# Spreading the per-head weight casts and their write-backs to scratch over the first three slabs

A Trainium2 kernel in raw Bass for eight cores, reviewed for correctness before it was run.

## The reference

~~~python
import numpy as np
import jax
import jax.numpy as jnp
def _softmax(x, axis=-1):
    return jax.nn.softmax(x, axis=axis)
def _gelu(x):
    return jax.nn.gelu(x, approximate=True)
def _silu(x):
    return jax.nn.silu(x)
def _sigmoid(x):
    return jax.nn.sigmoid(x)
def _layernorm(x, axis=-1, eps=1e-5):
    m = jnp.mean(x, axis=axis, keepdims=True)
    v = jnp.var(x, axis=axis, keepdims=True)
    return (x - m) / jnp.sqrt(v + eps)
def _scatter_add(tgt, idx, src, axis=0):
    return tgt.at[idx].add(src)
def _segment_sum(src, seg, n):
    return jax.ops.segment_sum(src, seg, n)
kernel_name = 'mk_macaron_d1_jaxref_2048_76a515'
def setup_inputs(seed: int = 0):
    np.random.seed(seed)
    _w = jnp.asarray
    def _L0_attn_setup():
        import jax, jax.numpy as jnp
        import numpy as np
        B, L, D, H = (2, 4096, 2048, 16)
        K = D // H
        V = D // H
        EPS = 1e-05
        def _gla_recurrence(q, k, v, g):
            qs = jnp.moveaxis(q, 1, 0)
            ks = jnp.moveaxis(k, 1, 0)
            vs = jnp.moveaxis(v, 1, 0)
            gs = jnp.moveaxis(g, 1, 0)
            def step(S, inp):
                qt, kt, vt, gt = inp
                S = S * jnp.exp(gt)[..., None] + kt[..., None] * vt[..., None, :]
                yt = jnp.einsum('bhk,bhkv->bhv', qt, S)
                return (S, yt)
            S0 = jnp.zeros((q.shape[0], H, K, V), q.dtype)
            S_final, ys = jax.lax.scan(step, S0, (qs, ks, vs, gs))
            return (jnp.moveaxis(ys, 0, 1), S_final)
        def _layernorm(x, gamma, beta):
            mu = jnp.mean(x, axis=-1, keepdims=True)
            var = jnp.mean(jnp.square(x - mu), axis=-1, keepdims=True)
            return (x - mu) * jax.lax.rsqrt(var + EPS) * gamma + beta
        def _reference_tuple_inner(x, Wq, Wk, Wv, Wg, Wo, gamma, beta):
            b, l, d = x.shape
            q = (x @ Wq.T).reshape(b, l, H, K) * K ** (-0.5)
            k = (x @ Wk.T).reshape(b, l, H, K)
            v = (x @ Wv.T).reshape(b, l, H, V)
            g = jax.nn.log_sigmoid(x @ Wg.T).reshape(b, l, H, K)
            y, final_state = _gla_recurrence(q, k, v, g)
            y = y.reshape(b, l, d)
            o = _layernorm(y, gamma, beta) @ Wo.T
            return (o, final_state)
        key = jax.random.key(seed)
        ks = jax.random.split(key, 7)
        s = D ** (-0.5)
        return {'x': jax.random.normal(ks[0], (B, L, D), jnp.float32), 'Wq': jax.random.normal(ks[1], (D, D), jnp.float32) * s, 'Wk': jax.random.normal(ks[2], (D, D), jnp.float32) * s, 'Wv': jax.random.normal(ks[3], (D, D), jnp.float32) * s, 'Wg': jax.random.normal(ks[4], (D, D), jnp.float32) * s, 'Wo': jax.random.normal(ks[5], (D, D), jnp.float32) * s, 'gamma': jnp.ones((D,), jnp.float32), 'beta': jnp.zeros((D,), jnp.float32)}
    _L0_attn_in = _L0_attn_setup()
    def _L0_ffn_setup():
        import jax, jax.numpy as jnp
        import numpy as np
        from functools import partial
        EPS = 1e-08
        @partial(jax.custom_vjp, nondiff_argnums=(2, 3))
        def ste_quantize(x, scale, clamp_min, clamp_max):
            return jnp.clip(jnp.round(x / scale), clamp_min, clamp_max)
        def _ste_fwd(x, scale, clamp_min, clamp_max):
            return (ste_quantize(x, scale, clamp_min, clamp_max), scale)
        def _ste_bwd(clamp_min, clamp_max, scale, g):
            return (g / scale, jnp.zeros_like(scale))
        ste_quantize.defvjp(_ste_fwd, _ste_bwd)
        key = jax.random.key(seed)
        kx, kw = jax.random.split(key)
        x = jax.random.normal(kx, (4, 4096, 2048), dtype=jnp.float32)
        weight = 0.006 * jax.random.normal(kw, (2048, 2048), dtype=jnp.float32)
        return {'x': x, 'weight': weight}
    _L0_ffn_in = _L0_ffn_setup()
    _d = {
        "L0_attn_x": _L0_attn_in["x"],
        "L0_attn_Wq": _L0_attn_in["Wq"],
        "L0_attn_Wk": _L0_attn_in["Wk"],
        "L0_attn_Wv": _L0_attn_in["Wv"],
        "L0_attn_Wg": _L0_attn_in["Wg"],
        "L0_attn_Wo": _L0_attn_in["Wo"],
        "L0_attn_gamma": _L0_attn_in["gamma"],
        "L0_attn_beta": _L0_attn_in["beta"],
        "L0_ffn_weight": _L0_ffn_in["weight"],
    }
    _x0 = _d["L0_attn_x"]
    _d["L0_attn_x"] = jax.random.normal(jax.random.fold_in(jax.random.key(seed), 1), (16, 2048, 2048), dtype=_x0.dtype)
    del _x0
    return _d
def reference(L0_attn_x, L0_attn_Wq, L0_attn_Wk, L0_attn_Wv, L0_attn_Wg, L0_attn_Wo, L0_attn_gamma, L0_attn_beta, L0_ffn_weight):
    def _L0_attn_ref(x, Wq, Wk, Wv, Wg, Wo, gamma, beta):
        import jax, jax.numpy as jnp
        import numpy as np
        B, L, D, H = (2, 4096, 2048, 16)
        K = D // H
        V = D // H
        EPS = 1e-05
        def _gla_recurrence(q, k, v, g):
            qs = jnp.moveaxis(q, 1, 0)
            ks = jnp.moveaxis(k, 1, 0)
            vs = jnp.moveaxis(v, 1, 0)
            gs = jnp.moveaxis(g, 1, 0)
            def step(S, inp):
                qt, kt, vt, gt = inp
                S = S * jnp.exp(gt)[..., None] + kt[..., None] * vt[..., None, :]
                yt = jnp.einsum('bhk,bhkv->bhv', qt, S)
                return (S, yt)
            S0 = jnp.zeros((q.shape[0], H, K, V), q.dtype)
            S_final, ys = jax.lax.scan(step, S0, (qs, ks, vs, gs))
            return (jnp.moveaxis(ys, 0, 1), S_final)
        def _layernorm(x, gamma, beta):
            mu = jnp.mean(x, axis=-1, keepdims=True)
            var = jnp.mean(jnp.square(x - mu), axis=-1, keepdims=True)
            return (x - mu) * jax.lax.rsqrt(var + EPS) * gamma + beta
        def _reference_tuple_inner(x, Wq, Wk, Wv, Wg, Wo, gamma, beta):
            b, l, d = x.shape
            q = (x @ Wq.T).reshape(b, l, H, K) * K ** (-0.5)
            k = (x @ Wk.T).reshape(b, l, H, K)
            v = (x @ Wv.T).reshape(b, l, H, V)
            g = jax.nn.log_sigmoid(x @ Wg.T).reshape(b, l, H, K)
            y, final_state = _gla_recurrence(q, k, v, g)
            y = y.reshape(b, l, d)
            o = _layernorm(y, gamma, beta) @ Wo.T
            return (o, final_state)
        return _reference_tuple_inner(x, Wq, Wk, Wv, Wg, Wo, gamma, beta)[0]
    def _L0_ffn_ref(x, weight):
        import jax, jax.numpy as jnp
        import numpy as np
        from functools import partial
        EPS = 1e-08
        @partial(jax.custom_vjp, nondiff_argnums=(2, 3))
        def ste_quantize(x, scale, clamp_min, clamp_max):
            return jnp.clip(jnp.round(x / scale), clamp_min, clamp_max)
        def _ste_fwd(x, scale, clamp_min, clamp_max):
            return (ste_quantize(x, scale, clamp_min, clamp_max), scale)
        def _ste_bwd(clamp_min, clamp_max, scale, g):
            return (g / scale, jnp.zeros_like(scale))
        ste_quantize.defvjp(_ste_fwd, _ste_bwd)
        alpha = jnp.maximum(jnp.mean(jnp.abs(weight)), EPS)
        w_q = ste_quantize(weight, alpha, -1.0, 1.0)
        beta = jnp.maximum(jnp.max(jnp.abs(x), axis=-1, keepdims=True) / 127.0, EPS)
        x_q = ste_quantize(x, beta, -127.0, 127.0)
        y = jnp.einsum('bsi,oi->bso', x_q, w_q)
        return y * alpha * beta
    x = L0_attn_x
    x = x + 0.5 * _L0_ffn_ref(_layernorm(x, axis=-1), L0_ffn_weight)
    x = x + _L0_attn_ref(_layernorm(x, axis=-1), L0_attn_Wq, L0_attn_Wk, L0_attn_Wv, L0_attn_Wg, L0_attn_Wo, L0_attn_gamma, L0_attn_beta)
    x = x + 0.5 * _L0_ffn_ref(_layernorm(x, axis=-1), L0_ffn_weight)
    return x
~~~

## The kernel before

This version passed the check below.

Parts that the change does not touch are left out, as marked.

~~~python
import numpy as np
import ml_dtypes
import contextlib
import concourse.bass as bass
import concourse.mybir as mybir
from concourse.bass_utils import run_bass_kernel_spmd
F32 = mybir.dt.float32
F16 = mybir.dt.float16
BF16 = mybir.dt.bfloat16
U16 = mybir.dt.uint16
ALU = mybir.AluOpType
ACTF = mybir.ActivationFunctionType
AX = mybir.AxisListType
D = 2048
NB = 16
H = 16
SEQ = 2
L = 2048
TPS = 4
SLAB = 512
MAGIC = 1536.0
NCORES = 8
class Count:
    def __init__(self, handle, known):
        self.h = handle
        self.n = 0
        self.known = known
        self.at = {}
    def up(self, *name, by=1):
        self.n += by
        self.at[name] = self.n
        return self.h, by
    def note(self, *name):
        self.at[name] = self.n
    def of(self, *name):
        return self.h, max(1, self.known.get(name, 1))
    def own(self):
        return self.h, max(1, self.n)
def emit(SEQ, L, known):
    NSLAB = L // SLAB
    NSL = SEQ * NSLAB
    nc = bass.Bass("TRN2", target_bir_lowering=False)
    dx = nc.dram_tensor("x", [SEQ * L, D], F32, kind="ExternalInput").ap()
    dwh = nc.dram_tensor("wh", [H, 128, NB * 384], F32, kind="ExternalInput").ap()
    dwv = nc.dram_tensor("wv", [4, 128, NB * 512], F32, kind="ExternalInput").ap()
    dwo = nc.dram_tensor("wo", [4, 128, NB * 512], F32, kind="ExternalInput").ap()
    dfw = nc.dram_tensor("fw", [4, 128, NB * 512], F32, kind="ExternalInput").ap()
    dgam = nc.dram_tensor("gamma", [128, NB], F32, kind="ExternalInput").ap()
    dbet = nc.dram_tensor("beta", [128, NB], F32, kind="ExternalInput").ap()
    dident = nc.dram_tensor("ident", [128, 128], BF16, kind="ExternalInput").ap()
    didenh = nc.dram_tensor("idenh", [128, 128], F16, kind="ExternalInput").ap()
    dcaus = nc.dram_tensor("caus", [128, 128], U16, kind="ExternalInput").ap()
    drest = nc.dram_tensor("rest", [128, SLAB], BF16, kind="ExternalInput").ap()
    dout = nc.dram_tensor("out", [SEQ * L, D], F32, kind="ExternalOutput").ap()
    s_h = nc.dram_tensor("s_h", [H, 128, NB * 384], BF16, kind="Internal").ap()
    s_v = nc.dram_tensor("s_v", [4, 128, NB * 512], BF16, kind="Internal").ap()
    s_o = nc.dram_tensor("s_o", [4, 128, NB * 512], BF16, kind="Internal").ap()
    s_f = nc.dram_tensor("s_f", [4, 128, NB * 512], BF16, kind="Internal").ap()
    xrows = dx.rearrange("(n p) d -> n p d", p=128)
    orows = dout.rearrange("(n p) d -> n p d", p=128)
    units = []
    unit_of = {}
    phases = []
    def add_phase(phase, blocks):
        phases.append(phase)
        for b in blocks:
            unit_of[phase, b] = len(units)
            units.append((phase, b))
    add_phase(("P1", 0), range(4))
    add_phase(("V", 0), range(4))
    for g in range(NSL - 1):
        add_phase(("H", g), range(H))
        add_phase(("P1", g + 1), range(4))
        add_phase(("P4", g), range(4))
        add_phase(("V", g + 1), range(4))
        if g + 2 < NSL:
            add_phase(("P5", g), range(4))
    add_phase(("H", NSL - 1), range(H))
    add_phase(("P5", NSL - 2), range(3))
    add_phase(("P4", NSL - 1), range(4))
    add_phase(("P6", NSL - 2), (3,))
    add_phase(("P5", NSL - 1), range(4))
    NU = len(units)
    PLAIN = {"V": (dwv, s_v), "H": (dwh, s_h), "P4": (dwo, s_o)}
    def late(h):
        return 1 if h % 4 == 3 else 0
    def is_cast(n):
        (kind, g), b = units[n]
        return kind in PLAIN and (g == 0 or (kind == "H" and g == late(b) == 1))
    def is_kept(n):
        (kind, g), b = units[n]
        if kind == "P1":
            return g == 0
        if kind == "H":
            return g == late(b)
        return kind in PLAIN and g == 0
    def kept_at(n):
        (kind, g), b = units[n]
        if kind == "H":
            return unit_of[("H", late(b)), b]
        return unit_of[(kind if kind in PLAIN else "P1", 0), b]
    aside = [unit_of[("V", 0), b] for b in (1, 2, 3)]
    turns = [n for n in range(NU) if n not in aside]
    turn_of = {n: i for i, n in enumerate(turns)}
    def ring_before(n):
        i = turn_of[n]
        return turns[i - 3] if i >= 3 else None
    def groups(phase):
        if phase[0] == "H":
            return 48
        if phase[0] == "P6":
            return 4
        return 12 if phase == ("P5", NSL - 2) else 16
    def col(phase, k):
        return 3 if phase[0] == "P6" else k // TPS
    base = {}
    total = 0
    for phase in phases:
        base[phase] = total
        total += groups(phase)
    counts = {}
    with contextlib.ExitStack() as ctx:
        def psum(name, shp, dt):
            return ctx.enter_context(nc.psum_tensor(name, shp, dt))
        def count(name):
            c = Count(ctx.enter_context(nc.semaphore(name)), known.get(name, {}))
            counts[name] = c
            return c
        bottom = (nc.sbuf_base + 63) // 64 * 64
        top = bottom
        def sb(name, cols, dt, width):
            nonlocal top
            t = nc.alloc_sbuf_tensor_at(name, [128, cols], dt, offset=top)
            top += (cols * width + 31) // 32 * 32
            return t
        ring = [sb(f"ring{i}", 8192, BF16, 2) for i in range(3)]
        xT1 = sb("xT1", 8192, BF16, 2)
        res0 = sb("res0", 8192, BF16, 2)
        nb = sb("nb", 8192, BF16, 2)
        stage_at = top
        xT0 = sb("xT0", 8192, BF16, 2)
        vy = sb("vy", 8192, BF16, 2)
        res1 = sb("res1", 8192, BF16, 2)
        S = [sb(f"S{i}", D, BF16, 2) for i in range(2)]
        qp = sb("qp", 8 * 512, BF16, 2)
        kdT = sb("kdT", 8 * 512, BF16, 2)
        Asb = sb("Asb", 8 * 512, BF16, 2)
        kt = [sb(f"kt{i}", 1024, BF16, 2) for i in range(2)]
        qt = sb("qt", 768, BF16, 2)
        kd = [sb(f"kd{i}", 512, BF16, 2) for i in range(2)]
        lsg = sb("lsg", SLAB, F32, 4)
        Cs = sb("Cs", SLAB, F32, 4)
        Dl = sb("Dl", SLAB, F32, 4)
        E1 = sb("E1", SLAB, BF16, 2)
        E2 = sb("E2", SLAB, BF16, 2)
        top = max(top, stage_at + 3 * 32768)
        ost = sb("ost", 4 * 512, F32, 4)
        sm = sb("sm", 20, F32, 4)
        smx = sb("smx", H * 20, F32, 4)
        ident = sb("ident_s", 128, BF16, 2)
        idenh = sb("idenh_s", 128, F16, 2)
        caus = sb("caus_s", 128, U16, 2)
        rest = sb("rest_s", SLAB, BF16, 2)
        gam = sb("gam", NB, F32, 4)
        bet = sb("bet", NB, F32, 4)
        eps5 = sb("eps5", 1, F32, 4)
        epsy = sb("epsy", 1, F32, 4)
        one1 = sb("one1", 1, F32, 4)
        onesf = sb("onesf", 128, F32, 4)
        accw = sb("accw", 16, F32, 4)
        acc1 = sb("acc1", 1, F32, 4)
        alph = sb("alph", 1, F32, 4)
        thrP = sb("thrP", 1, F32, 4)
        KINDS = "ALYC"
        bn = {k: sb(f"bn{k}", 96, F32, 4) for k in KINDS}
        mv = {k: sb(f"mv{k}", 8, F32, 4) for k in KINDS}
        lnv = {k: sb(f"lnv{k}", 4, F32, 4) for k in KINDS}
        rs = {k: sb(f"rs{k}", 4, F32, 4) for k in KINDS}
        mxb = {k: sb(f"mxb{k}", 16, F32, 4) for k in "AC"}
        mnb = {k: sb(f"mnb{k}", 16, F32, 4) for k in "AC"}
        mx4 = {k: sb(f"mx4{k}", 4, F32, 4) for k in "AC"}
        mn4 = {k: sb(f"mn4{k}", 4, F32, 4) for k in "AC"}
        be = {k: sb(f"be{k}", 4, F32, 4) for k in "AC"}
        sf = {k: sb(f"sf{k}", 4, F32, 4) for k in "AC"}
        cb = {k: sb(f"cb{k}", 4, F32, 4) for k in "AC"}
        co = {k: sb(f"co{k}", 4, F32, 4) for k in "AC"}
        cop = sb("cop", 4, F32, 4)
        assert top <= nc.sbuf_usable_end, (top, nc.sbuf_usable_end)
        fw32 = [nc.alloc_sbuf_tensor_at("fw32_0", [128, 8192], F32, offset=bottom + 16384)]
        for u in range(1, 4):
            fw32.append(nc.alloc_sbuf_tensor_at(f"fw32_{u}", [128, 8192], F32,
                                                offset=stage_at + (u - 1) * 32768))
        first_at = stage_at, stage_at + 3 * 16384, stage_at + 4 * 16384
        firsts = [nc.alloc_sbuf_tensor_at(f"first{i}", [128, 8192], BF16, offset=first_at[i]) for i in range(3)]
        xT = [xT0, xT1]
        res = [res0, res1]
        ostb = ost[:].bitcast(BF16)
        pj = [psum(f"pj{i}", [128, 512], F32) for i in range(3)]
        pA = psum("pA", [128, 512], F32)
        pY = psum("pY", [128, 512], F32)
        pP = psum("pP", [128, 512], F32)
        pT = [psum(f"pT{i}", [128, 1024], BF16) for i in range(2)]
        TD, VD, SD = count("TD"), count("VD"), count("SD")
        CL = count("consts_in")
        FL = [count(f"fw_in{i}") for i in range(16)]
        XL = [[count(f"x_in{i}_{t}") for t in range(TPS)] for i in range(2)]
        RL = [count(f"unit_in{i}") for i in range(3)]
        RC = [count(f"unit_cast{i}") for i in range(6)]
        WB = [count(f"unit_out{i}") for i in range(6)]
        OD = [count(f"out_done{i}") for i in range(4)]
        XE = [count(f"x_early{t}") for t in range(TPS)]
        XT = [count(f"turned{t}") for t in range(TPS)]
        KX = [count(f"keys_turned{i}") for i in range(2)]
        def xTof(g):
            return xT[(g + 1) % 2]
        def xs(g, t):
            return res[g % 2][:, t * D:(t + 1) * D]
        def xe(t):
            return (qp, kdT)[t // 2][:, (t % 2) * D:(t % 2 + 1) * D]
        def nbt(t):
            return nb[:, t * D:(t + 1) * D]
        def bank(phase, k):
            return pj[(base[phase] + k) % 3]
        def emptied(phase, k):
            on_act = phase[0] == "V" or (phase[0] == "H" and k % 3 == 0)
            return (SD if on_act else VD).of("ev", phase, k)
        def place(n):
            return 3 + aside.index(n) if n in aside else turn_of[n] % 3
        def buf(n):
            return firsts[aside.index(n)] if n in aside else ring[turn_of[n] % 3]
        def landed(n):
            return (RC if is_cast(n) else RL)[place(n)].of(n)
        def group_before(phase, k):
            if k >= 3:
                return phase, k - 3
            i = phases.index(phase)
            if i == 0:
                return None
            p = phases[i - 1]
            return p, groups(p) + k - 3
        def step_before(g, hg, t):
            if t > 0:
                return g, hg, t - 1
            if hg > 0:
                return g, hg - 1, 3
            return (g - 1, 3, 3) if g > 0 else None
        def first_tile(g, t):
            return g % NSLAB == 0 and t == 0
        def crossed(kind, g):
            return (kind in "AL" and g >= 2) or (kind == "C" and g < NSL - 1)
        def keys_crossed(g):
            return g > 0
        nb_sets = [("A", 0), ("L", 0)]
        for g in range(NSL):
            nb_sets += [("A", g + 1), ("Y", g), ("L", g + 1), ("C", g)]
        nb_sets = [s for s in nb_sets if s[1] < NSL]
        TA = {12: (0, 1), 13: (2, 3), 14: (4, 5), 15: (6, 7)}
        RAW = {1: ("m0", "x0"), 2: ("n0", "m1"), 3: ("x1",), 4: ("n1",), 5: ("m2",), 6: ("x2",), 7: ("n2",),
               8: ("m3",), 9: ("x3",), 10: ("n3",)}
        def turns_of_y(g, k):
            if g + 1 < NSL:
                return (k - 8,) if k >= 8 else ()
            return (2 * k - 16, 2 * k - 15) if k >= 8 else ()
        def nb_read(kind, g, t):
            i = nb_sets.index((kind, g))
            if i == 0:
                return None
            before = nb_sets[i - 1]
            return XT[t].of(*before) if crossed(*before) else TD.of("turn", *before, 7)
        blk = ctx.enter_context(nc.Block())
        @blk.sync
        def _(e):
            for i in range(16):
                u, q = i // 4, i % 4
                cs = slice(q * 2048, (q + 1) * 2048)
                e.dma_start(out=fw32[u][:, cs], in_=dfw[u][:, cs]).then_inc(*FL[i].up(by=16))
            def store(done, t):
                (kind, g), b = done
                e.wait_ge(*VD.of("ev", (kind, g), (0 if kind == "P6" else b * TPS) + t))
                e.dma_start(out=orows[g * TPS + t][:, b * 512:(b + 1) * 512],
                            in_=ost[:, t * 512:(t + 1) * 512]).then_inc(*OD[t].up(g, b, by=16))
            def cross(kind, g, t):
                e.wait_ge(*VD.of("nb", kind, g, t))
                e.dma_start_transpose(out=xTof(g)[:].rearrange("p (ic s) -> p ic s", s=SLAB)
                                      [:, :, t * 128:(t + 1) * 128], in_=nbt(t)
                                      ).then_inc(*XT[t].up(kind, g, by=16))
            def cross_keys(g, h):
                e.wait_ge(*VD.of("kd", g, h))
                e.wait_ge(*(TD.of("kv", g, h // 4 - 2, 3) if h >= 8 else TD.of("kv", g - 1, h // 4 + 2, 3)))
                e.dma_start_transpose(out=kdT[:, (h % 8) * 512:(h % 8 + 1) * 512].rearrange("p (t c) -> p t c", c=128),
                                      in_=kd[h % 2][:]).then_inc(*KX[h % 2].up(g, h, by=16))
            def crossings(done):
                (kind, g), b = done
                if kind == "H" and crossed("A", g + 1) and 6 <= b <= 9 and g + 1 < NSL:
                    cross("A", g + 1, b - 6)
                if kind == "P1" and crossed("L", g) and b == 3:
                    cross("L", g, 0)
                if kind == "P4" and crossed("L", g + 1) and g + 1 < NSL and b == 0:
                    cross("L", g + 1, 1)
                if kind == "P4" and crossed("L", g + 1) and g + 1 < NSL and b == 1:
                    cross("L", g + 1, 2)
                    cross("L", g + 1, 3)
                if kind == "P4" and crossed("C", g) and b == 3:
                    cross("C", g, 0)
                if kind == "V" and g > 0 and b == 0:
                    cross("C", g - 1, 1)
                if kind == "V" and g > 0 and b == 1:
                    cross("C", g - 1, 2)
                    cross("C", g - 1, 3)
            for n in range(NU + 3):
                done = units[n - 3] if n >= 3 else (("none", 0), 0)
                if done[0][0] in ("P5", "P6"):
                    for t in range(3):
                        store(done, t)
                if done[0][0] == "H" and keys_crossed(done[0][1]):
                    cross_keys(done[0][1], done[1])
                if n < NU:
                    (kind, g), b = units[n]
                    cols = NB * (384 if kind == "H" else 512)
                    scratch = PLAIN[kind][1] if kind in PLAIN else s_f
                    if not is_cast(n) and not is_kept(n):
                        before, kept = ring_before(n), kept_at(n)
                        e.wait_ge(*TD.of("unit", before))
                        if is_kept(before):
                            e.wait_ge(*WB[place(before)].of(before))
                        e.wait_ge(*WB[place(kept)].of(kept))
                        e.dma_start(out=buf(n)[:, 0:cols], in_=scratch[b]).then_inc(*RL[place(n)].up(n, by=16))
                    elif is_kept(n):
                        e.wait_ge(*(VD.of("tern", n, 3) if kind == "P1" else RC[place(n)].of(n)))
                        e.dma_start(out=scratch[b], in_=buf(n)[:, 0:cols]).then_inc(*WB[place(n)].up(n, by=16))
                if done[0][0] in ("P5", "P6"):
                    store(done, 3)
                else:
                    crossings(done)
            for t in range(TPS):
                e.wait_ge(*OD[t].of(NSL - 1, 3))
        @blk.gpsimd
        def _(e):
            def load_x(g):
                for t in range(TPS):
                    e.dma_start(out=xs(g, t), in_=xrows[g * TPS + t]).then_inc(*XL[g % 2][t].up(g, by=16))
            load_x(0)
            e.dma_start(out=ident[:], in_=dident).then_inc(*CL.up(by=16))
            e.dma_start(out=idenh[:], in_=didenh).then_inc(*CL.up(by=16))
            e.dma_start(out=caus[:], in_=dcaus).then_inc(*CL.up(by=16))
            e.dma_start(out=rest[:], in_=drest).then_inc(*CL.up(by=16))
            e.dma_start(out=gam[:], in_=dgam).then_inc(*CL.up(by=16))
            e.dma_start(out=bet[:], in_=dbet).then_inc(*CL.up("all", by=16))
            def cast(n):
                (kind, g), b = units[n]
                cols = NB * (384 if kind == "H" else 512)
                if n in aside:
                    e.wait_ge(*VD.of("tern", aside.index(n) + 1, 3))
                else:
                    before = ring_before(n)
                    e.wait_ge(*TD.of("unit", before))
                    if is_kept(before):
                        e.wait_ge(*WB[place(before)].of(before))
                e.dma_start(out=buf(n)[:, 0:cols], in_=PLAIN[kind][0][b]).then_inc(*RC[place(n)].up(n, by=16))
            cast(aside[0])
            cast(aside[1])
            cast(unit_of[("V", 0), 0])
            cast(aside[2])
            cast(unit_of[("H", 0), 0])
            cast(unit_of[("H", 0), 1])
            load_x(1)
            for h in range(2, H):
                cast(unit_of[("H", 0), h])
            for b in range(4):
                cast(unit_of[("P4", 0), b])
            for g in range(2, NSL + 1):
                if g < NSL:
                    e.wait_ge(*TD.of("Y", g - 2, 3, 3))
                    if g == 2:
                        e.wait_ge(*TD.of("fat", ("P4", 0), 15))
                    for t in range(TPS):
                        e.dma_start(out=xe(t), in_=xrows[g * TPS + t]).then_inc(*XE[t].up(g, by=16))
                    e.wait_ge(*VD.of("ev", ("P5", g - 2), 15))
                    load_x(g)
                if g == 2:
                    for h in range(H):
                        if late(h):
                            cast(unit_of[("H", 1), h])
        @blk.tensor
        def _(e):
            ti = 0
            def turn(kind, g, i):
                nonlocal ti
                half = kind in "AC"
                if i == 0:
                    e.wait_ge(*VD.of("nb", kind, g, 3))
                if ti >= 2:
                    e.wait_ge(*(VD if ti < 10 else SD).of("pT", ti - 2))
                for j in range(2):
                    for t in range(TPS):
                        src = nbt(t)[:, (2 * i + j) * 128:(2 * i + j + 1) * 128]
                        dst = pT[ti % 2][:, (j * 4 + t) * 128:(j * 4 + t + 1) * 128]
                        tr = e.transpose(dst.bitcast(F16) if half else dst,
                                         src.bitcast(F16) if half else src,
                                         idenh[:] if half else ident[:])
                tr.then_inc(*TD.up("turn", kind, g, i))
                ti += 1
            def open_bank(phase, k):
                before = group_before(phase, k)
                if before is not None:
                    e.wait_ge(*emptied(*before))
            def fat(phase, kind, after=None):
                g = phase[1]
                xt = xTof(g)[:].bitcast(F16) if kind in "AC" else xTof(g)[:]
                def block(k, n, ic):
                    t = k % TPS
                    if crossed(kind, g):
                        if k < TPS and ic == 0:
                            e.wait_ge(*XT[t].of(kind, g))
                    elif k == 0 and ic % 2 == 0:
                        e.wait_ge(*(VD if phase == ("P1", 0) else SD).of("xT", kind, g, ic // 2))
                    return e.matmul(bank(phase, k)[:], xt[:, ic * SLAB + t * 128:ic * SLAB + (t + 1) * 128],
                                    buf(n)[:, ic * 512:(ic + 1) * 512], start=ic == 0, stop=ic == NB - 1)
                lead = 0
                if phase == ("P1", 0):
                    for q in range(4):
                        e.wait_ge(*VD.of("tern", 0, q))
                        for lead in range(3):
                            for ic in range(4 * q, 4 * q + 4):
                                mm = block(lead, 0, ic)
                            if q == 3:
                                mm.then_inc(*TD.up("fat", phase, lead))
                    lead = 3
                for k in range(lead, groups(phase)):
                    t = k % TPS
                    n = unit_of[phase, col(phase, k)]
                    if t == 0 and n >= 4:
                        e.wait_ge(*landed(n))
                    open_bank(phase, k)
                    for ic in range(NB):
                        if t == 0 and n < 4 and ic % 4 == 0:
                            e.wait_ge(*VD.of("tern", n, ic // 4))
                        mm = block(k, n, ic)
                    mm.then_inc(*TD.up("fat", phase, k))
                    if t == TPS - 1:
                        TD.note("unit", n)
                    if after is not None:
                        after(k)
            def post(g, h):
                nonlocal ti
                if not keys_crossed(g):
                    e.wait_ge(*VD.of("kd", g, h))
                    e.wait_ge(*SD.of("pT", ti - 2))
                    for t in range(TPS):
                        tr = e.transpose(pT[ti % 2][:, t * 128:(t + 1) * 128],
                                         kd[h % 2][:, t * 128:(t + 1) * 128], ident[:])
                    tr.then_inc(*TD.up("kdT", g, h))
                    ti += 1
                e.wait_ge(*VD.of("qo", g, h))
                if g or h:
                    e.wait_ge(*(VD.of("Asb", g, h - 1) if h else VD.of("Asb", g - 1, H - 1)))
                for t in range(TPS):
                    e.matmul(pA[:, t * 128:(t + 1) * 128], kt[h % 2][:, t * 256:t * 256 + 128],
                             qt[:, t * 192:t * 192 + 128], start=t == 0, stop=False, skip_group_check=True)
                    mm = e.matmul(pA[:, t * 128 + 64:(t + 1) * 128], kt[h % 2][:, t * 256 + 128:t * 256 + 256],
                                  qt[:, t * 192 + 128:t * 192 + 192], start=False, stop=t == TPS - 1,
                                  skip_group_check=True)
                mm.then_inc(*TD.up("A", g, h))
            def step(g, hg, t):
                now = S[(g * TPS + t) % 2]
                if t == 0:
                    if keys_crossed(g):
                        e.wait_ge(*KX[0].of(g, 4 * hg + 2))
                        e.wait_ge(*KX[1].of(g, 4 * hg + 3))
                    else:
                        e.wait_ge(*SD.of("kdT", g, 4 * hg + 3))
                    e.wait_ge(*VD.of("Asb", g, 4 * hg + 3))
                before = step_before(g, hg, t)
                if before is not None:
                    e.wait_ge(*VD.of("S", *before))
                for i in range(4):
                    h = 4 * hg + i
                    mm = e.matmul(pP[:, i * 128:(i + 1) * 128],
                                  kdT[:, (h % 8) * 512 + t * 128:(h % 8) * 512 + (t + 1) * 128],
                                  vy[:, t * D + h * 128:t * D + (h + 1) * 128], start=True, stop=True)
                mm.then_inc(*TD.up("kv", g, hg, t))
                if before is not None:
                    e.wait_ge(*SD.of("y", *before))
                first = first_tile(g, t)
                for i in range(4):
                    h = 4 * hg + i
                    rows = slice((h % 8) * 512 + t * 128, (h % 8) * 512 + (t + 1) * 128)
                    mm = e.matmul(pY[:, i * 128:(i + 1) * 128], Asb[:, rows],
                                  vy[:, t * D + h * 128:t * D + (h + 1) * 128], start=True, stop=first)
                    if not first:
                        mm = e.matmul(pY[:, i * 128:(i + 1) * 128], qp[:, rows],
                                      now[:, h * 128:(h + 1) * 128], start=False, stop=True)
                mm.then_inc(*TD.up("Y", g, hg, t))
            def heads(g):
                phase = ("H", g)
                xt = xTof(g)
                for h in range(H):
                    n = unit_of[phase, h]
                    e.wait_ge(*landed(n))
                    for j in range(3):
                        open_bank(phase, 3 * h + j)
                        for ic in range(NB):
                            mm = e.matmul(bank(phase, 3 * h + j)[:],
                                          buf(n)[:, ic * 384 + j * 128:ic * 384 + (j + 1) * 128],
                                          xt[:, ic * SLAB:(ic + 1) * SLAB],
                                          start=ic == 0, stop=ic == NB - 1)
                        mm.then_inc(*TD.up("proj", g, h, j))
                        if j == 2:
                            TD.note("unit", n)
                        if j == 1 and h > 0:
                            post(g, h - 1)
                    if h >= 4:
                        step(g, h // 4 - 1, h % 4)
                    if g + 1 < NSL and not crossed("A", g + 1) and h in TA:
                        for i in TA[h]:
                            turn("A", g + 1, i)
            def tail(g, k):
                if k == 1:
                    post(g, H - 1)
                if 2 <= k <= 5:
                    step(g, 3, k - 2)
                for i in turns_of_y(g, k):
                    turn("Y", g, i)
            def after_output(g, k):
                if not crossed("L", g + 1) and 6 <= k < 14:
                    turn("L", g + 1, k - 6)
            def after_last(k):
                if k >= 2:
                    for i in range(4 * k - 8, 4 * k - 4):
                        turn("C", NSL - 1, i)
            e.wait_ge(*CL.of("all"))
            for i in range(8):
                turn("A", 0, i)
                if i == 5:
                    e.wait_ge(*VD.of("acc1"))
                    e.matmul(pA[:, 0:1], onesf[:], acc1[:], start=True, stop=True).then_inc(*TD.up("alpha"))
            fat(("P1", 0), "A")
            for i in range(8):
                turn("L", 0, i)
            fat(("V", 0), "L")
            for g in range(NSL - 1):
                heads(g)
                fat(("P1", g + 1), "A", lambda k, g=g: tail(g, k))
                fat(("P4", g), "Y", lambda k, g=g: after_output(g, k))
                fat(("V", g + 1), "L")
                if g + 2 < NSL:
                    fat(("P5", g), "C")
            g = NSL - 1
            heads(g)
            fat(("P5", g - 1), "C", lambda k: tail(g, k))
            fat(("P4", g), "Y")
            fat(("P6", g - 1), "C", after_last)
            fat(("P5", g), "C")
        @blk.vector
        def _(e):
            def mu4(kind):
                return mv[kind][:].rearrange("p (t c) -> p t c", c=2)[:, :, 0]
            def finish(kind, g, alpha_known=True):
                e.wait_ge(*VD.own())
                for t in range(TPS):
                    e.bn_aggr(mv[kind][:, 2 * t:2 * t + 2], bn[kind][:, 24 * t:24 * t + 24]
                              ).then_inc(*VD.up("var", kind, g))
                if kind not in "AC":
                    e.wait_ge(*SD.of("rstd", kind, g))
                    return
                hi, lo = mx4[kind][:], mn4[kind][:]
                e.tensor_reduce(hi, mxb[kind][:].rearrange("p (t b) -> p t b", b=4), AX.X, ALU.max
                                ).then_inc(*VD.up())
                e.tensor_reduce(lo, mnb[kind][:].rearrange("p (t b) -> p t b", b=4), AX.X, ALU.min
                                ).then_inc(*VD.up())
                e.wait_ge(*VD.own())
                e.tensor_tensor(hi, hi, mu4(kind), ALU.subtract).then_inc(*VD.up())
                e.tensor_tensor(lo, mu4(kind), lo, ALU.subtract).then_inc(*VD.up())
                e.wait_ge(*VD.own())
                e.tensor_tensor(hi, hi, lo, ALU.max).then_inc(*VD.up())
                e.wait_ge(*SD.of("rstd", kind, g))
                e.wait_ge(*VD.own())
                e.tensor_tensor(hi, hi, rs[kind][:], ALU.mult).then_inc(*VD.up())
                e.wait_ge(*VD.own())
                e.tensor_scalar(be[kind][:], hi, 1.0 / 127.0, 1e-8, ALU.mult, ALU.max).then_inc(*VD.up())
                e.wait_ge(*VD.own())
                e.reciprocal(sf[kind][:], be[kind][:]).then_inc(*VD.up())
                if alpha_known:
# ... lines 584 to 615 left out
            def extremes(kind, src, t, b):
                cs = slice(b * 512, (b + 1) * 512)
                c = t * 4 + b
                e.tensor_reduce(mxb[kind][:, c:c + 1], src[:, cs], AX.X, ALU.max).then_inc(*VD.up())
                e.tensor_reduce(mnb[kind][:, c:c + 1], src[:, cs], AX.X, ALU.min).then_inc(*VD.up())
            def raw_moments(src, t):
                for b in range(4):
# ... lines 623 to 626 left out
            def raw_minima(src, t):
                e.tensor_reduce(mnb["A"][:, t * 4:t * 4 + 4], src.rearrange("p (b c) -> p b c", b=4),
                                AX.X, ALU.min).then_inc(*VD.up())
            def ternary(u, q):
                cs = slice(q * 2048, (q + 1) * 2048)
# ... lines 632 to 636 left out
                e.scalar_tensor_tensor(ring[u % 3][:, cs], fw32[u][:, cs], thrP[:], tmp,
                                       ALU.is_gt, ALU.min).then_inc(*VD.up("tern", u, q))
            def add_in(phase, k, combo):
                b, t = k // TPS, k % TPS
# ... lines 641 to 1009 left out
_NC_CACHE = None
def kernel(L0_attn_x, L0_attn_Wq, L0_attn_Wk, L0_attn_Wv, L0_attn_Wg, L0_attn_Wo,
           L0_attn_gamma, L0_attn_beta, L0_ffn_weight):
    global _NC_CACHE
    if _NC_CACHE is None:
        _NC_CACHE = build_program()
# ... lines 1016 to 1034 left out
~~~

## The change

The bf16 copies of the per-head weights go to DRAM scratch so that later slabs can reload them without a cast. The change staggers that work: `late(h)` now gives each head slab 0, 1 or 2 as the one in which its copy is written out, and until then the head is cast again from the fp32 input. `is_cast` and the gpsimd cast loop are generalised to match. The aim is to spread the write-back traffic more evenly instead of having most of it in the first slab.

~~~diff
--- before.py
+++ after.py
@@ -82,12 +82,12 @@
     add_phase(("P5", NSL - 1), range(4))
     NU = len(units)
     PLAIN = {"V": (dwv, s_v), "H": (dwh, s_h), "P4": (dwo, s_o)}
     def late(h):
-        return 1 if h % 4 == 3 else 0
+        return min((0, 1, 0, 2, 1, 0, 1, 2)[h % 8], NSL - 1)
     def is_cast(n):
         (kind, g), b = units[n]
-        return kind in PLAIN and (g == 0 or (kind == "H" and g == late(b) == 1))
+        return kind in PLAIN and (g <= late(b) if kind == "H" else g == 0)
     def is_kept(n):
         (kind, g), b = units[n]
         if kind == "P1":
             return g == 0
@@ -376,12 +376,11 @@
                     for t in range(TPS):
                         e.dma_start(out=xe(t), in_=xrows[g * TPS + t]).then_inc(*XE[t].up(g, by=16))
                     e.wait_ge(*VD.of("ev", ("P5", g - 2), 15))
                     load_x(g)
-                if g == 2:
-                    for h in range(H):
-                        if late(h):
-                            cast(unit_of[("H", 1), h])
+                for h in range(H):
+                    if late(h) >= g - 1:
+                        cast(unit_of[("H", g - 1), h])
         @blk.tensor
         def _(e):
             ti = 0
             def turn(kind, g, i):
~~~

## The check

The check is the build for the chip, then a run in the instruction-level simulator with its race detector on. The run must end, and the outputs must be finite and agree with the reference within bounds. The ways it can end:

A. it passes
B. a data race: two accesses to the same memory (SBUF, PSUM or DRAM) that nothing orders, a PSUM bank conflict among them
C. a semaphore race: a wait that different increments can meet, or an increment or clear that is not ordered with a wait and can change what the wait sees
D. deadlock or hang: instructions wait on each other for ever, whether the build finds the cycle, the simulator stops, or the run times out
E. NaN or inf turns up in an output or on the way
F. wrong values: finite, but they differ from the reference by more than the check allows
G. a read of memory that was never written or still holds another tile's data, or an access out of bounds
H. the build refuses the kernel: no space, an operand or instruction that the hardware rules do not allow, or a check of the builder such as low-precision accumulation
I. the chip stops the program with an error

## The review, before the run

The run is taken at SEQ=2 and L=2048, so NSL=8. `late` over h%8 is 0,1,0,2,1,0,1,2. In H1 the cast heads are h%8 in {1,3,4,6,7}, and those with h%8 in {1,4,6} are kept. In H2 the heads 3, 7, 11 and 15 are cast and kept. From slab 3 on every head comes from scratch.

**Coverage.** `is_cast` is `g <= late(b)`. The gpsimd loop casts slab g-1 when `late(h) >= g - 1`, for g from 2, and H0 is cast explicitly. Each cast unit is therefore cast exactly once. A unit that is cast but not kept (H1 head 3) takes neither branch on sync, and `landed` picks RC for it. Safe.

**Scratch read after write.** Reloads wait on `WB[place(kept)].of(kept)`, and `kept_at` uses the same `late`. Safe.

**Ring slot reuse.** Both loaders wait `TD.of("unit", before)`, and WB when `before` is kept. At most one cast and one write-back per slot are in flight, so RC and WB values stay unambiguous. RC increments follow unit order on gpsimd. Safe.

**Numerics and shapes.** The same cast DMA with the same 6144 columns is used, so values do not change.

**Queue order on sync, the doubtful place.** Sync is one in-order stream that mixes output stores with weight transfers. In iteration n it does three things in turn:
- it stores tiles 0 to 2 of `units[n - 3]` if that unit is P5;
- it handles unit n;
- it runs `store(done, 3)`.

For a kept head the middle step blocks on `RC[place(n)].of(n)`, which needs gpsimd's cast to have landed.

Let P5 of slab 0 start at unit s. Blocks 0 to 3 are s to s+3, H1 head 0 is s+4 and H1 head 1 is s+5. Head 1 now has `late` = 1, so it is kept at g=1. In iteration s+5, `done` is unit s+2, which is P5 block 2:
1. Sync stores block 2, tiles 0 to 2.
2. Sync waits for RC of H1 head 1.
3. Only afterwards would it store block 2, tile 3.

Gpsimd in its g=2 trip runs `e.wait_ge(*VD.of("ev", ("P5", g - 2), 15))`, then `load_x(2)`, and only then the H1 casts, with head 1 first. So RC of head 1 needs event 15 of P5 slab 0, which is block 3, tile 3.

Event 15 fills `ost[:, 1536:2048]`. `ost` has only `4 * 512` columns, one slot per tile, and every block's store reads the slot for its t. The event marks the result as being in `ost`, because `store` waits on it. Block 3 tile 3 therefore cannot be written before block 2 tile 3 has left. The vector code is not shown, but the previous version passed, so a wait on `OD[3]` for (0, 2) must exist. That store sits behind sync's RC wait.

The cycle is:
- sync waits for RC of H1 head 1;
- gpsimd waits for VD event 15;
- vector waits for OD[3] of (0, 2);
- sync has not issued that store.

No other engine issues it. Tensor then starves at H1 head 1 as well.

**Why the old pattern escaped.** The first H1 cast was head 3, unit s+7, whose `done` is H1 head 0. All P5 stores had been issued by iteration s+6. An ordinary reload in that position waits only for TD of unit n-3 and WB, which do not depend on the next block's evacuation. The H2 casts also begin at head 3 and would be fine, as would H1 heads 4 and 6.

**Other gpsimd order.** The last H1 cast is still head 15, so the g=3 early load of x is no further behind than before.

Least trusted: the sync branch `elif is_kept(n)` for H1 head 1, standing before `store(done, 3)`. Only a build with NSL=2, where P5 does not precede H1, would avoid it.

Chances: A 4%, B 1%, C 1%, D 91%, E 0.5%, F 1%, G 0.5%, H 0.5%, I 0.5%.

Forecast: D

## The result

The version deadlocked.

~~~text
DeadlockException: Deadlock detected!
simulate(): machine quiescent with 5 timeline(s) still parked — deadlock:
  core 0 I-1678: parked on SemWait { wait: SyncWait { sync_type: semaphore, id: 101, ant_name: Some("VD"), wait_mode: sem_ge_imm, wait_value: Some(618), wait_reg: None }, receive_overhead_ns: 8 }
  core 0 I-22709: parked on SemWait { wait: SyncWait { sync_type: semaphore, id: 146, ant_name: Some("out_done3"), wait_mode: sem_ge_imm, wait_value: Some(48), wait_reg: None }, receive_overhead_ns: 11 }
  core 0 I-252: parked on SemWait { wait: SyncWait { sync_type: semaphore, id: 133, ant_name: Some("unit_cast2"), wait_mode: sem_ge_imm, wait_value: Some(128), wait_reg: None }, receive_overhead_ns: 0 }
  core 0 I-29031: parked on SemWait { wait: SyncWait { sync_type: semaphore, id: 101, ant_name: Some("VD"), wait_mode: sem_ge_imm, wait_value: Some(620), wait_reg: None }, receive_overhead_ns: 4 }
  core 0 I-5179: parked on SemWait { wait: SyncWait { sync_type: semaphore, id: 101, ant_name: Some("VD"), wait_mode: sem_ge_imm, wait_value: Some(618), wait_reg: None }, receive_overhead_ns: 12 }
  Core 0: PL waits for DVE, DVE waits for SP, SP waits for PL.
  Core 0: PL is stuck at I-1678 (EventSemaphore, just before kernel.py:341): VD (Sem101) is 617 and must be >= 618. DVE I-22710 (TensorScalarPtr, kernel.py:829) would add 1, but comes 1 instruction after I-22709, where DVE is stuck; 3165 more instructions would add to it.
  Core 0: DVE is stuck at I-22709 (EventSemaphore, just before kernel.py:829): out_done3 (Sem146) is 32 and must be >= 48. SP I-255 (DMACopy, kernel.py:280) would add 16, but comes 3 instructions after I-252, where SP is stuck; 29 more instructions would add to it.
  Core 0: SP is stuck at I-252 (EventSemaphore, just before kernel.py:330): unit_cast2 (Sem133) is 112 and must be >= 128. PL I-1684 (DMACopy, kernel.py:359) would add 16, but comes 6 instructions after I-1678, where PL is stuck; 3 more instructions would add to it.
  Core 0: ACT is stuck at I-29031 (EventSemaphore, just before kernel.py:907): VD (Sem101) is 617 and must be >= 620. DVE I-22710 (TensorScalarPtr, kernel.py:829) would add 1, but comes 1 instruction after I-22709, where DVE is stuck; 3165 more instructions would add to it.
  Core 0: PE is stuck at I-5179 (EventSemaphore, just before kernel.py:502): VD (Sem101) is 617 and must be >= 618. DVE I-22710 (TensorScalarPtr, kernel.py:829) would add 1, but comes 1 instruction after I-22709, where DVE is stuck; 3165 more instructions would add to it.
~~~

## The repair

A later version passed the same check. Against the failing version:

~~~diff
--- before.py
+++ after.py
@@ -77,19 +77,19 @@
             add_phase(("P5", g), range(4))
     add_phase(("H", NSL - 1), range(H))
     add_phase(("P5", NSL - 2), range(3))
     add_phase(("P4", NSL - 1), range(4))
     add_phase(("P6", NSL - 2), (3,))
     add_phase(("P5", NSL - 1), range(4))
     NU = len(units)
     PLAIN = {"V": (dwv, s_v), "H": (dwh, s_h), "P4": (dwo, s_o)}
     def late(h):
-        return min((0, 1, 0, 2, 1, 0, 1, 2)[h % 8], NSL - 1)
+        return min((0, 0, 0, 1, 2, 0, 1, 2, 1, 0, 2, 1, 2, 0, 1, 1)[h], NSL - 1)
     def is_cast(n):
         (kind, g), b = units[n]
         return kind in PLAIN and (g <= late(b) if kind == "H" else g == 0)
     def is_kept(n):
         (kind, g), b = units[n]
         if kind == "P1":
             return g == 0
         if kind == "H":
             return g == late(b)
~~~

## Why

The change gives head 1 `late` = 1, which makes H1 head 1 a kept unit. Sync must now write it out, and that wait lands between two stores of the previous phase's output.

**Positions.** With NSL = 8, P5 of slab 0 is units 36 to 39 and H1 starts at unit 40, so H1 head 1 is unit 41. In sync's iteration n = 41, `done` is unit 38, which is P5 block 2. In code order sync does the following:
1. It stores block 2, tiles 0 to 2.
2. It waits on `RC[place(n)].of(n)` for head 1.
3. It writes head 1 to scratch.
4. It reaches `store(done, 3)`, which waits on VD and then issues block 2, tile 3.

In gpsimd's first trip, g = 2, the wait `e.wait_ge(*VD.of("ev", ("P5", g - 2), 15))` follows the early loads of x. Then comes `load_x(g)` with four DMAs, and only then the cast of H1 head 1.

On vector, the message puts a wait for out_done3 ≥ 48 just ahead of the instruction that raises VD from 617 to 618. `ost` has one 512-column slot per tile, so block 3 tile 3 reuses the slot of block 2 tile 3.

**The cycle.** Sync waits at step 2 for the cast, which lies after gpsimd's event wait. Gpsimd waits for event 15, which lies after vector's out_done3 wait. Vector waits for sync's step 4, which lies after step 2.

**The message agrees by count.**
- out_done3 is 32, so blocks 0 and 1 are stored. The third store would make 48. Eight slabs of four blocks give 32 tile-3 stores, which is two done, this one, and the 29 more reported.
- Head 1 has turn 38, so its slot is 2. Earlier casts into slot 2 are H0 heads 0, 3, 6, 9, 12 and 15, and P4 block 1. That is seven casts, or 112, and head 1 is the eighth, at 128.
- Gpsimd's cast is six instructions past its wait: the four loads, one TD wait, then the DMA.
- Sync's store is three past its wait: the write-back, the VD wait, then the DMA.

PE also waits for VD 618. In H1, the bank for k = 2 was last used by P5 k = 15, so PE is held in head 0, at `open_bank`. PE and ACT are victims outside the cycle. What ACT wants with VD 620 lies in lines left out.

**The repair.** In the new table heads 0, 1 and 2 have `late` = 0. H1 heads 0 to 2 are now all reloads, which wait only on TD and WB. The first kept H1 head is head 3, unit 43, whose `done` is H1 head 0. By then sync has issued every P5 store of slab 0. H2 is safe in the same way, since its first kept head is 4.

This cures the cycle rather than silencing the check. It rests on the choice of table, though, and nothing in the printed code guards the constraint.

Within the table, the entry that matters is head 1. By the same trace head 0 must also be 0, as it already was. Head 2 would not close this cycle, because the tile-3 store of block 2 precedes it. The other changed entries keep the split at six, six and four heads per slab and play no part in this cycle. Changing head 1 alone to 0 should be enough; not run.

The failing run stopped at slab 1, so it shows nothing about its later slabs.

## On a chip

The chip would hang too: the three waits are met only by instructions queued behind other waits in the cycle, and this does not depend on timing. The order comes from the code and the tool message. The Trainium skill, page "Debugging Trainium Hangs", lists an unsatisfiable set of semaphore waits as a usual cause of a kernel hang.

## The review in hindsight

The review was right. The deciding step was to write out sync's iteration s+5 and see that the RC wait for H1 head 1 stands before `store(done, 3)` of P5 block 2. It then followed gpsimd's event-15 wait back to the single `ost` slot per tile. The vector-side OD wait was inferred from the buffer size and the earlier pass, and the message confirms it as out_done3 ≥ 48.

One detail was wrong: "Tensor then starves at H1 head 1 as well". PE is parked on VD 618, not on head 1's cast. `group_before(("H", 1), 2)` gives P5 k = 15, so `open_bank` stops PE in head 0's third projection, before head 1. This does not alter the cycle or the forecast.

## What to carry to other kernels

When a change alters which items take a blocking path in an in-order queue, list what stands behind the new wait in that queue. Then check whether the awaited work needs any of it. Here a wait for a cast was put ahead of an output store, and the cast sat behind an event that needed the store. Work out the first affected item at a phase boundary by position, since here the same wait two units later, at head 3 in the version before, did no harm.
